# A change to a kernel

A Trainium2 kernel in raw Bass. Each change is traced through the code before it is run; then its result is given, and at the end why.

## The inputs

From the reference program:

~~~python
kernel_name = 'mk_macaron_d2_jaxref_r8_c3f962'
~~~

The reference program's inputs, by name, type and shape:

~~~text
L0_attn_x: float32 [16, 256, 128]
L0_attn_norm1_w: float32 [128]
L0_attn_Wx: float32 [128, 128]
L0_attn_Wy: float32 [128, 128]
L0_attn_conv_w: float32 [4, 128]
L0_attn_conv_b: float32 [128]
L0_attn_Wi: float32 [128, 128]
L0_attn_Wa: float32 [128, 128]
L0_attn_lam: float32 [128]
L0_attn_Wo: float32 [128, 128]
L0_attn_norm2_w: float32 [128]
L0_attn_Wg: float32 [128, 512]
L0_attn_Wu: float32 [128, 512]
L0_attn_Wd: float32 [512, 128]
L0_ffn_weight_q: int8 [128, 128]
L0_ffn_weight_scale: float32 [128]
L0_ffn_bias: float32 [128]
L1_attn_Wq: float32 [128, 128]
L1_attn_bq: float32 [128]
L1_attn_Wk: float32 [128, 128]
L1_attn_bk: float32 [128]
L1_attn_Wv: float32 [128, 128]
L1_attn_bv: float32 [128]
L1_attn_Wg: float32 [128, 128]
L1_attn_bg: float32 [128]
L1_attn_Wo: float32 [128, 128]
L1_attn_bo: float32 [128]
L1_ffn_Wg_s: float32 [256, 128]
L1_ffn_Wu_s: float32 [256, 128]
L1_ffn_Wd_s: float32 [128, 256]
L1_ffn_Wg: float32 [8, 256, 128]
L1_ffn_Wu: float32 [8, 256, 128]
L1_ffn_Wd: float32 [8, 128, 256]
L1_ffn_Wr: float32 [8, 128]
L1_ffn_rb: float32 [8]
~~~

## The kernel

This version passes the check below. Parts that the changes do not touch are left out, as marked.

~~~python
from contextlib import ExitStack
import concourse.bass as bass
from concourse import mybir
ALU = mybir.AluOpType
ACT = mybir.ActivationFunctionType
AX = mybir.AxisListType
F32 = mybir.dt.float32
BF16 = mybir.dt.bfloat16
I32 = mybir.dt.int32
U8 = mybir.dt.uint8
P = 128
B, S, D = 16, 256, 128
TOKENS = B * S
GROUP = 512
TILES = GROUP // P
GROUPS = TOKENS // GROUP
PAIRS = GROUPS // 2
SEQS = GROUP // S
HID = 512
HJ = HID // P
TAPS = 4
PAD = TAPS - 1
E_ROUTED, E_ALL, INNER = 8, 9, 256
IJ = INNER // P
SHARED = E_ROUTED
TOP_K = 2
NT = TOP_K * TOKENS // P + E_ROUTED
REGION = TOKENS + P
BLK = 4
NB = NT // BLK
LEVELS = 7
LN_EPS, RMS_EPS, Q_EPS = 1e-5, 1e-6, 1e-6
MAGIC = 1.5 * 2.0 ** 23
C_CONST = 8.0
N1W, CW0, CB, LAM, N2W, BQ, BK, BG = 0, 1, 5, 6, 7, 8, 9, 10
NCOLS = 11
R_WS, R_QB, R_BV, R_BO, R_RB = 0, P, 2 * P, 3 * P, 4 * P
NROWS = 4 * P + E_ROUTED
K_ID, K_BEFORE, K_LOWER, K_REGION, K_PAD, K_J, K_J128 = 0, P, 2 * P, 2 * P + 64, 2 * P + 72, 2 * P + 80, 2 * P + 80 + NT
NCONST = 2 * P + 80 + 2 * NT
def macaron_kernel(nc, x_in, wq64, cols_in, rows_in, l0_sq, l0_gu, l0_dn, l1_sq, moe_gu, moe_dn, moe_r,
                   consts_in, masks_in, rows_by_expert, rows_done, out):
    with ExitStack() as ctx:
        def sb(name, shape, dt=F32):
            return ctx.enter_context(nc.sbuf_tensor(name, shape, dt))
        def sem(name):
            return ctx.enter_context(nc.semaphore(name))
# ... lines 48 to 59 left out
        padidx = sb("padidx", [P, E_ROUTED], I32)
        cmp = sb("cmp", [P, NT, E_ROUTED])
        cmpt = sb("cmpt", [P, NT, E_ROUTED])
        etabf = sb("etabf", [P, NT])
        stab = sb("stab", [P, NT])
        rtabf = sb("rtabf", [P, NT])
        etab = sb("etab", [P, NB, BLK], I32)
# ... lines 67 to 82 left out
        e_gu = sb("e_gu", [P, E_ALL, 2, INNER])
        e_dn = sb("e_dn", [P, E_ALL, IJ, P])
        w_r = sb("w_r", [P, E_ROUTED])
        consts = sb("consts", [P, NCONST])
        ident = consts[:, K_ID:K_ID + P]
# ... lines 88 to 100 left out
        def two(name, shape, dt=F32):
            return [sb(f"{name}{h}", shape, dt) for h in range(2)]
# ... lines 103 to 121 left out
        xc = two("xc", [P, SEQS, S])
        bufA = two("bufA", [P, GROUP])
        bufB = two("bufB", [P, GROUP])
        bufC = two("bufC", [P, GROUP])
        bufD = two("bufD", [P, GROUP])
        bufE = two("bufE", [P, GROUP])
        h1 = two("h1", [P, TILES, P])
        ss = two("ss", [P, TILES])
        gate = two("gate", [P, HJ, GROUP])
        hid = two("hid", [P, HJ, GROUP])
        masks_wide = hid[0][:, :, :].rearrange("p j c -> p (j c)").bitcast(I32)
        at = two("at", [P, GROUP])
        across = two("across", [P, SEQS, P])
        tseg = two("tseg", [P, GROUP])
        tseg2 = two("tseg2", [P, GROUP // 2])
        probs = two("probs", [P, TILES, E_ROUTED])
        gt = two("gt", [P, TILES, E_ROUTED, E_ROUTED])
        eq = two("eq", [P, TILES, E_ROUTED, E_ROUTED])
        rank = two("rank", [P, TILES, E_ROUTED])
        chosen = two("chosen", [P, TILES, E_ROUTED], BF16)
        slot = two("slot", [P, TILES, E_ROUTED])
        slotf = two("slotf", [P, TOP_K, TILES, E_ROUTED])
        scoref = two("scoref", [P, TOP_K, TILES, E_ROUTED])
        sidx = two("sidx", [P, TOP_K * TILES], I32)
        gi = two("gi", [P, TOP_K * TILES], I32)
        sc = two("sc", [P, TOP_K * TILES])
        got = two("got", [P, TOP_K * TILES, P])
        tin = [sb(f"tin{k}", [P, P]) for k in range(BLK)]
        tout = [sb(f"tout{k}", [P, P]) for k in range(BLK)]
        tint = two("tint", [P, P])
        tsil = two("tsil", [P, INNER])
        thid = two("thid", [P, INNER])
        thidt = two("thidt", [P, IJ, P])
        bank = [ctx.enter_context(nc.psum_tensor(f"bank{i}", [P, GROUP], F32)) for i in range(8)]
        def pb(h, k):
            return bank[4 * h + k]
        s_load = sem("s_load")
        s_load2 = sem("s_load2")
# ... lines 160 to 190 left out
        s_place = sem("s_place")
        s_scat = [sem(f"s_scat{h}") for h in range(2)]
        s_tab = sem("s_tab")
        s_zero = sem("s_zero"); s_zfill = sem("s_zfill"); s_pad = sem("s_pad")
        s_sg = sem("s_sg"); s_su = sem("s_su"); s_silu = sem("s_silu"); s_sh = sem("s_sh"); s_sd = sem("s_sd")
        s_xsh = sem("s_xsh")
        s_gi = sem("s_gi"); s_sc = sem("s_sc"); s_add0 = sem("s_add0"); s_add1 = sem("s_add1")
        s_got = [sem(f"s_got{h}") for h in range(2)]
        s_in = [sem(f"s_in{k}") for k in range(BLK)]
        s_st = [sem(f"s_st{k}") for k in range(BLK)]
        s_tt = sem("s_tt"); s_ttc = sem("s_ttc"); s_tgu = sem("s_tgu"); s_tsil = sem("s_tsil")
        s_thid = sem("s_thid"); s_tht = sem("s_tht"); s_thc = sem("s_thc"); s_tdn = sem("s_tdn")
        s_tyc = sem("s_tyc")
        s_out = sem("s_out")
        LOADS = 13
        rows_done_flat = rows_done
        rows_done = rows_done.rearrange("(b k p) d -> p b k d", b=NB, k=BLK)
        def xg(i, h):
            return x[:, i, h, :].rearrange("p (t d) -> p t d", t=TILES)
        def seqs(buf):
            return buf[:, :].rearrange("p (b s) -> p b s", b=SEQS)
        def n(i, h, ph=0):
            return 2 * i + (h + 1 + GROUPS * ph)
        def tile_mm(pe, ps, lhs, rhs, w=P):
            for t in range(TILES):
                m = pe.matmul(ps[:, t * w:(t + 1) * w], lhs[:, t * P:(t + 1) * P], rhs, start=True, stop=True)
            return m
        def transposes(pe, ps, src, idn):
            for t in range(TILES):
                m = pe.transpose(ps[:, t * P:(t + 1) * P], src[:, t, :], idn)
            return m
        def ln_vector(dve, i, ph):
            for h in range(2):
# ... lines 224 to 246 left out
        def ln_gpsimd(pool, i, ph):
            for h in range(2):
                pool.wait_ge(s_mv, n(i, h, ph))
                pool.tensor_tensor(ve[h][:, :], var[h][:, :], ln_eps[:, :], ALU.add).then_inc(s_ve, 1)
                pool.wait_ge(s_ve, n(i, h, ph))
                pool.tensor_tensor(rstd[h][:, :], ve[h][:, :], neg_half[:, :], ALU.pow).then_inc(s_rstd, 1)
        def xt_tensor(pe, i, ph, k):
            for h in range(2):
                pe.wait_ge(s_xn, n(i, h, ph))
                transposes(pe, pb(h, 0), xn[h], ident).then_inc(s_xtr, 1)
        def xt_scalar(act, i, k):
            for h in range(2):
                act.wait_ge(s_xtr, n(i, h, k))
                act.activation(xt[h][:, :], pb(h, 0)[:, :], ACT.Copy).then_inc(s_xt, 1)
        block = ctx.enter_context(nc.Block())
        def quant_vector(dve, i, p, ph):
            ln_vector(dve, i, ph)
            for h in range(2):
                dve.wait_ge(s_xn, n(i, h, ph))
                dve.tensor_reduce(amax[h][:, :], xn[h][:, :, :], AX.X, ALU.max,
                                  apply_absolute_value=True).then_inc(s_amax, 1)
            for h in range(2):
                dve.wait_ge(s_amax, n(i, h, p))
# ... lines 270 to 297 left out
        def quant_gpsimd(pool, i, p, ph):
            ln_gpsimd(pool, i, ph)
            for h in range(2):
                pool.wait_ge(s_xn, n(i, h, ph))
                pool.tensor_tensor(xg(i, h), xg(i, h), half_qb[:, :, :], ALU.add).then_inc(s_qxb, 1)
        def quant_tensor(pe, i, p):
            for h in range(2):
                pe.wait_ge(s_qi, n(i, h, p))
                transposes(pe, pb(h, 0)[:, 0:GROUP // 2].bitcast(BF16), qi[h], ident_bf[:, :]).then_inc(s_qtr, 1)
            for h in range(2):
                pe.wait_ge(s_qit, n(i, h, p))
                tile_mm(pe, pb(h, 1), qit[h], wq[:, :]).then_inc(s_qy, 1)
        def quant_scalar(act, i, p):
            for h in range(2):
                act.wait_ge(s_qtr, n(i, h, p))
                act.activation(qit[h][:, :], pb(h, 0)[:, 0:GROUP // 2].bitcast(BF16), ACT.Copy).then_inc(s_qit, 1)
        def l0_vector(dve, i, ph):
            ln_vector(dve, i, ph)
# ... lines 316 to 365 left out
        def l0_gpsimd(pool, i, ph):
# ... lines 367 to 376 left out
            for h in range(2):
                pool.wait_ge(s_sig, n(i, h))
                pool.tensor_tensor(bufB[h][:, :].rearrange("p (b s) -> p b s", b=SEQS),
                                   seqs(bufB[h]), xc[h][:, :, :], ALU.mult).then_inc(s_ix, 1)
            for h in range(2):
                pool.wait_ge(s_sq, n(i, h))
                pool.wait_ge(s_ix, n(i, h))
                pool.tensor_tensor(bufB[h][:, :], bufD[h][:, :], bufB[h][:, :], ALU.mult).then_inc(s_b, 1)
            for h in range(2):
                pool.wait_ge(s_ss, n(i, h))
# ... lines 387 to 392 left out
        def l0_tensor(pe, i):
            for h in range(2):
                pe.wait_ge(s_t, n(i, h))
                transposes(pe, pb(h, 0), tt[h], ident).then_inc(s_ttr, 1)
            for h in range(2):
                pe.wait_ge(s_tx, n(i, h))
                pe.matmul(pb(h, 1)[:, :], wx_n[:, 0, :], xt[h][:, :], start=True, stop=True).then_inc(s_xb, 1)
            for h in range(2):
                pe.matmul(pb(h, 2)[:, :], wx_n[:, 1, :], xt[h][:, :], start=True, stop=True).then_inc(s_y, 1)
            for h in range(2):
                pe.wait_ge(s_conv, i * (2 * PAD) + (2 * (PAD - 1) + h + 1))
                pe.matmul(pb(h, 3)[:, :], w_sq[:, 3, :], xc[h][:, :, :], start=True, stop=True)
                pe.matmul(pb(h, 0)[:, :], w_sq[:, 2, :], xc[h][:, :, :], start=True, stop=True).then_inc(s_gates, 1)
            for h in range(2):
                pe.wait_ge(s_hy, n(i, h))
                tile_mm(pe, pb(h, 1), bufE[h], w_sq[:, 4, :]).then_inc(s_mix, 1)
            for h in range(2):
                pe.wait_ge(s_u, n(i, h))
                transposes(pe, pb(h, 3), tt[h], ident).then_inc(s_utr, 1)
            for j in range(HJ):
                for h in range(2):
# ... lines 414 to 417 left out
                    pe.matmul(pb(h, 2 * (j % 2))[:, :], wgu_n[:, 0, j * P:(j + 1) * P], xt[h][:, :],
                              start=True, stop=True).then_inc(s_fg, 1)
                    pe.matmul(pb(h, 1 + 2 * (j % 2))[:, :], wgu_n[:, 1, j * P:(j + 1) * P], xt[h][:, :],
                              start=True, stop=True).then_inc(s_fu, 1)
            for h in range(2):
                pe.wait_ge(s_hid, i * (2 * HJ) + (2 * (HJ - 1) + h + 1))
# ... lines 424 to 428 left out
        def l0_scalar(act, i):
            for h in range(2):
                act.wait_ge(s_ttr, n(i, h))
                act.activation(xt[h][:, :], pb(h, 0)[:, :], ACT.Copy).then_inc(s_tx, 1)
            for h in range(2):
                act.wait_ge(s_xb, n(i, h))
# ... lines 435 to 437 left out
            for h in range(2):
                act.wait_ge(s_gates, n(i, h))
                act.activation(bufA[h][:, :], pb(h, 3)[:, :], ACT.Sigmoid)
                act.activation(bufB[h][:, :], pb(h, 0)[:, :], ACT.Sigmoid).then_inc(s_sig, 1)
            for h in range(2):
                act.wait_ge(s_sig, n(i, h))
                act.activation(bufA[h][:, :], bufA[h][:, :], ACT.Exp, scale=decay[:, 0:1]).then_inc(s_a, 1)
            for h in range(2):
                act.wait_ge(s_om, n(i, h))
# ... lines 447 to 456 left out
            for h in range(2):
                act.wait_ge(s_utr, n(i, h))
                act.activation(xt[h][:, :], pb(h, 3)[:, :], ACT.Copy).then_inc(s_ut, 1)
            for j in range(HJ):
                for h in range(2):
                    act.wait_ge(s_fg, i * (2 * HJ) + (2 * j + h + 1))
                    act.activation(gate[h][:, j, :], pb(h, 2 * (j % 2))[:, :], ACT.Gelu_apprx_tanh).then_inc(s_gelu, 1)
        def route_vector(dve, i, p, ph):
# ... lines 465 to 470 left out
            for h in range(2):
# ... lines 472 to 474 left out
                dve.tensor_tensor(gt[h][:, :, :, :], pj, pe_, ALU.is_gt)
                dve.tensor_tensor(eq[h][:, :, :, :], pj, pe_, ALU.is_equal).then_inc(s_cmp, 1)
            for h in range(2):
                dve.wait_ge(s_cmp, n(i, h, p))
# ... lines 479 to 481 left out
            for h in range(2):
                dve.wait_ge(s_cml, n(i, h, p))
                dve.tensor_tensor(gt[h][:, :, :, :], gt[h][:, :, :, :], eq[h][:, :, :, :], ALU.add).then_inc(s_cms, 1)
            for h in range(2):
                dve.wait_ge(s_cms, n(i, h, p))
                dve.tensor_reduce(rank[h][:, :, :], gt[h][:, :, :, :], AX.X, ALU.add).then_inc(s_rank, 1)
            for h in range(2):
                dve.wait_ge(s_rank, n(i, h, p))
# ... lines 490 to 512 left out
            for j in range(IJ):
                for h in range(2):
                    dve.wait_ge(s_silu, 2 * IJ * i + (2 * j + h + 1 + GROUPS * IJ * p))
                    dve.wait_ge(s_su, 2 * IJ * i + (2 * j + h + 1 + GROUPS * IJ * p))
                    dve.tensor_tensor(hid[h][:, j, :], gate[h][:, j, :], pb(h, 3)[:, :], ALU.mult).then_inc(s_sh, 1)
            for h in range(2):
# ... lines 519 to 523 left out
        def route_gpsimd(pool, i, p, ph):
            ln_gpsimd(pool, i, ph)
            for h in range(2):
                pool.wait_ge(s_idx, n(i, h, p))
                pool.tensor_tensor(place[:, i, h, :].rearrange("p (t e) -> p t e", t=TILES), slot[h][:, :, :],
                                   region[:, None, :].to_broadcast([P, TILES, E_ROUTED]), ALU.subtract).then_inc(s_place, 1)
                for r in range(TOP_K):
                    for t in range(TILES):
                        k = r * TILES + t
                        pool.indirect_dma_start(out=rows_by_expert, out_offset=bass.IndirectOffsetOnAxis(
                            ap=sidx[h][:, k:k + 1], axis=0), in_=xn[h][:, t, :], in_offset=None).then_inc(s_scat[h], 16)
        def route_tensor(pe, i, p, ph):
# ... lines 536 to 539 left out
            def shared_up(j, h):
                if j:
                    pe.wait_ge(s_sh, 2 * IJ * i + (2 * (j - 1) + h + 1 + GROUPS * IJ * p))
                pe.matmul(pb(h, 2)[:, :], e_gu[:, SHARED, 0, j * P:(j + 1) * P], xt[h][:, :],
                          start=True, stop=True).then_inc(s_sg, 1)
                pe.matmul(pb(h, 3)[:, :], e_gu[:, SHARED, 1, j * P:(j + 1) * P], xt[h][:, :],
                          start=True, stop=True).then_inc(s_su, 1)
            shared_up(0, 0)
            shared_up(0, 1)
# ... lines 549 to 560 left out
            for h in range(2):
                pe.wait_ge(s_sh, 2 * IJ * i + (2 * (IJ - 1) + h + 1 + GROUPS * IJ * p))
                for t in range(TILES):
                    for j in range(IJ):
# ... lines 565 to 567 left out
        def route_scalar(act, i, p):
            xt_scalar(act, i, [0, 2][p])
            for h in range(2):
                act.wait_ge(s_rlb, n(i, h, p))
                act.activation(probs[h][:, :, :], probs[h][:, :, :], ACT.Sigmoid).then_inc(s_pr, 1)
            for j in range(IJ):
                for h in range(2):
                    act.wait_ge(s_sg, 2 * IJ * i + (2 * j + h + 1 + GROUPS * IJ * p))
                    act.activation(gate[h][:, j, :], pb(h, 2)[:, :], ACT.Silu).then_inc(s_silu, 1)
        TAB = 10
        def tables_vector(dve, p):
            k = [TAB * p]
            def done(ins):
                k[0] += 1
                ins.then_inc(s_tab, 1)
                dve.wait_ge(s_tab, k[0])
            def over_e(a, w):
                return a[:, None, :].to_broadcast([P, w, E_ROUTED])
            dve.wait_ge(s_slot, (GROUPS + 1) * (p + 1))
            done(dve.tensor_tensor(cnt[:, :], carry[0][:, :], region, ALU.subtract))
# ... lines 588 to 592 left out
            dve.tensor_tensor(tl[:, 2, :], cum[:, :], tiles_e[:, :], ALU.subtract)
            done(dve.tensor_tensor(cmp[:, :, :], consts[:, K_J:K_J + NT, None].to_broadcast([P, NT, E_ROUTED]),
                                   over_e(cum, NT), ALU.is_ge))
            dve.tensor_scalar(start_row[:, :], tl[:, 2, :], float(P), None, ALU.mult)
            dve.tensor_tensor(cmpt[:, :, :], cmp[:, :, :], over_e(tiles_e, NT), ALU.mult)
            dve.tensor_reduce(etab[:, :, :].rearrange("p a b -> p (a b)"), cmp[:, :, :], AX.X, ALU.add)
            done(dve.tensor_reduce(etabf[:, :], cmp[:, :, :], AX.X, ALU.add))
            dve.tensor_reduce(stab[:, :], cmpt[:, :, :], AX.X, ALU.add)
# ... lines 601 to 604 left out
            done(dve.scalar_tensor_tensor(out=rtabf[:, :], in0=etabf[:, :], scalar=float(REGION),
                                          in1=consts[:, K_J128:K_J128 + NT], op0=ALU.mult, op1=ALU.add))
            dve.scalar_tensor_tensor(out=rtab[:, :, :].rearrange("p a b -> p (a b)"), in0=stab[:, :], scalar=-float(P),
                                     in1=rtabf[:, :], op0=ALU.mult, op1=ALU.add)
            done(dve.tensor_tensor(comp2[:, :, :, :],
                                   first2[:, :, :, :].rearrange("p a h (r c) -> p (a h) r c", r=TOP_K),
                                   comp[:, :, None, :].to_broadcast([P, PAIRS * 2, TOP_K, TILES * E_ROUTED]), ALU.mult))
            done(dve.tensor_reduce(gidx[:, :, :, :].rearrange("p a h k -> p (a h k)"),
                                   comp2[:, :, :, :].rearrange("p g r (t e) -> p (g r t) e", e=E_ROUTED), AX.X, ALU.add))
        def pad_gpsimd(pool, p):
            pool.wait_ge(s_tab, TAB * p + 2)
            for e in range(E_ROUTED):
                pool.indirect_dma_start(out=rows_by_expert, out_offset=bass.IndirectOffsetOnAxis(
                    ap=padidx[:, e:e + 1], axis=0), in_=zeros[:, 0:P], in_offset=None).then_inc(s_pad, 16)
        def lag(i, k, d):
            b, kk = (i, k - d) if k >= d else (i - 1, k - d + BLK)
            if isinstance(i, int) and not 0 <= b < NB:
                return None
            return b, kk
        def cnt_at(b, k, p, back=0):
            if isinstance(b, int):
                v = BLK * b + k + 1 - back + NT * p
                return v if v > 0 else None
            return b * BLK + (k + 1 - back + NT * p)
        def wait_tiles(eng, s, v):
            if v is not None:
                eng.wait_ge(s, v)
        def over_blocks(eng, block_of):
            block_of(0)
            with eng.Fori(1, NB) as i:
                block_of(i)
            block_of(NB)
        def experts_sync(sp_, p):
            sp_.wait_ge(s_scat[0], 16 * TOP_K * TILES * PAIRS * (p + 1))
            sp_.wait_ge(s_scat[1], 16 * TOP_K * TILES * PAIRS * (p + 1))
            sp_.wait_ge(s_pad, 16 * E_ROUTED * (p + 1))
            sp_.wait_ge(s_tab, TAB * (p + 1))
            def block_of(i):
                for k in range(BLK):
                    if isinstance(i, int) and i >= NB:
                        continue
                    row = sp_.value_load(rtab[0:1, i, k:k + 1], min_val=0, max_val=E_ROUTED * REGION + (E_ROUTED - 1) * P)
                    v = cnt_at(i, k, p, BLK)
                    wait_tiles(sp_, s_tt, v)
                    sp_.dma_start(tin[k][:, :], rows_by_expert[bass.ds(row, P), :]).then_inc(s_in[k], 16)
            over_blocks(sp_, block_of)
        def experts_tensor(pe, p):
            def transpose_in(b, k):
                pe.wait_ge(s_in[k], b * 16 + 16 * (1 + NB * p))
                wait_tiles(pe, s_ttc, cnt_at(b, k, p, 2))
                pe.transpose(bank[2 + k % 2][:, 0:P], tin[k][:, :], ident).then_inc(s_tt, 1)
            def up(b, k):
                e = pe.value_load(etab[0:1, b, k:k + 1], min_val=0, max_val=E_ROUTED)
                wait_tiles(pe, s_ttc, cnt_at(b, k, p))
                wait_tiles(pe, s_thid, cnt_at(b, k, p, 2))
                pe.matmul(bank[k % 2][:, :], tint[k % 2][:, :],
                          e_gu[:, e, :, :].rearrange("p a n -> p (a n)"), start=True, stop=True).then_inc(s_tgu, 1)
            def transpose_hidden(b, k):
                wait_tiles(pe, s_thid, cnt_at(b, k, p))
                wait_tiles(pe, s_thc, cnt_at(b, k, p, 2))
                for j in range(IJ):
                    m = pe.transpose(bank[4 + k % 2][:, j * P:(j + 1) * P], thid[k % 2][:, j * P:(j + 1) * P], ident)
                m.then_inc(s_tht, 1)
            def down(b, k):
                e = pe.value_load(etab[0:1, b, k:k + 1], min_val=0, max_val=E_ROUTED)
                wait_tiles(pe, s_thc, cnt_at(b, k, p))
                wait_tiles(pe, s_tyc, cnt_at(b, k, p, 2))
                for j in range(IJ):
                    m = pe.matmul(bank[6 + k % 2][:, 0:P], thidt[k % 2][:, j, :], e_dn[:, e, j, :],
                                  start=(j == 0), stop=(j == IJ - 1))
                m.then_inc(s_tdn, 1)
            pe.wait_ge(s_tab, TAB * (p + 1))
            pe.wait_ge(s_xsh, GROUPS * (p + 1))
            def block_of(i):
                for k in range(BLK):
                    for d, stage in enumerate((transpose_in, up, transpose_hidden, down)):
                        at_ = lag(i, k, d)
                        if at_:
                            stage(*at_)
            over_blocks(pe, block_of)
        def experts_scalar(act, p):
            def silu(b, k):
                wait_tiles(act, s_tgu, cnt_at(b, k, p))
                wait_tiles(act, s_thid, cnt_at(b, k, p, 2))
                act.activation(tsil[k % 2][:, :], bank[k % 2][:, 0:INNER], ACT.Silu).then_inc(s_tsil, 1)
            def copy_hidden(b, k):
                wait_tiles(act, s_tht, cnt_at(b, k, p))
                wait_tiles(act, s_tdn, cnt_at(b, k, p, 2))
                act.activation(thidt[k % 2][:, :, :], bank[4 + k % 2][:, 0:INNER].rearrange("p (j c) -> p j c", j=IJ),
                               ACT.Copy).then_inc(s_thc, 1)
            def store(b, k):
                wait_tiles(act, s_tyc, cnt_at(b, k, p))
                act.dma_start(rows_done[:, b, k, :], tout[k][:, :]).then_inc(s_st[k], 16)
            def block_of(i):
                for k in range(BLK):
                    for d, stage in ((1, silu), (2, copy_hidden), (4, store)):
                        at_ = lag(i, k, d)
                        if at_:
                            stage(*at_)
            over_blocks(act, block_of)
        def experts_vector(dve, p):
            def copy_in(b, k):
                wait_tiles(dve, s_tt, cnt_at(b, k, p))
                wait_tiles(dve, s_tgu, cnt_at(b, k, p, 2))
                dve.tensor_copy(tint[k % 2][:, :], bank[2 + k % 2][:, 0:P]).then_inc(s_ttc, 1)
            def hidden(b, k):
                wait_tiles(dve, s_tsil, cnt_at(b, k, p))
                wait_tiles(dve, s_tht, cnt_at(b, k, p, 2))
                dve.tensor_tensor(thid[k % 2][:, :], tsil[k % 2][:, :], bank[k % 2][:, INNER:2 * INNER],
                                  ALU.mult).then_inc(s_thid, 1)
            def copy_out(b, k):
                wait_tiles(dve, s_tdn, cnt_at(b, k, p))
                if not (isinstance(b, int) and b == 0 and p == 0):
                    dve.wait_ge(s_st[k], b * 16 + 16 * NB * p)
                dve.tensor_copy(tout[k][:, :], bank[6 + k % 2][:, 0:P]).then_inc(s_tyc, 1)
            def block_of(i):
                for k in range(BLK):
                    for d, stage in ((0, copy_in), (1, hidden), (3, copy_out)):
                        at_ = lag(i, k, d)
                        if at_:
                            stage(*at_)
            over_blocks(dve, block_of)
        def fetch_vector(dve, i, p, after=None):
            for h in range(2):
                if after is not None:
                    dve.wait_ge(s_add1, n(after, h))
                dve.tensor_copy(gi[h][:, :], gidx[:, i, h, :]).then_inc(s_gi, 1)
        def fetch_gpsimd(pool, i, p):
            for h in range(2):
                pool.wait_ge(s_gi, n(i, h, p))
                pool.tensor_tensor(sc[h][:, :], score[:, i, h, :], half8[:, :], ALU.mult).then_inc(s_sc, 1)
                for k in range(TOP_K * TILES):
                    pool.indirect_dma_start(out=got[h][:, k, :], out_offset=None, in_=rows_done_flat,
                                            in_offset=bass.IndirectOffsetOnAxis(ap=gi[h][:, k:k + 1], axis=0)
                                            ).then_inc(s_got[h], 16)
        def stored(pool, p):
            for k in range(BLK):
                pool.wait_ge(s_st[k], 16 * NB * (p + 1))
        def combine_vector(dve, i, p):
            for r in range(TOP_K):
                for h in range(2):
                    if r == 0:
                        dve.wait_ge(s_sc, n(i, h, p))
                        dve.wait_ge(s_got[h], 16 * TOP_K * TILES * (i + (1 + PAIRS * p)))
                    else:
                        dve.wait_ge(s_add0, n(i, h, p))
                    for t in range(TILES):
                        k = r * TILES + t
                        m = dve.scalar_tensor_tensor(out=xg(i, h)[:, t, :], in0=got[h][:, k, :], scalar=sc[h][:, k:k + 1],
                                                     in1=xg(i, h)[:, t, :], op0=ALU.mult, op1=ALU.add)
                    m.then_inc(s_add1 if r else s_add0, 1)
        COPIES = LEVELS + 1
        def halves(buf, w):
            return buf[:, :].rearrange("p (b two r) -> p b two r", two=2, r=w)
        def gla_vector(dve, i, ph):
            ln_vector(dve, i, ph)
# ... lines 761 to 765 left out
            for h in range(2):
                dve.wait_ge(s_qk, n(i, h))
                dve.tensor_tensor(bufA[h][:, :], bufD[h][:, :], tseg[h][:, :], ALU.mult).then_inc(s_q0, 1)
            for lv in range(LEVELS):
                w = 1 << lv
# ... lines 771 to 804 left out
        def gla_gpsimd(pool, i, ph):
            ln_gpsimd(pool, i, ph)
            for h in range(2):
                pool.wait_ge(s_xn, n(i, h, ph))
                pool.tensor_tensor(xg(i, h), xg(i, h), rows[:, None, R_BO:R_BO + P].to_broadcast([P, TILES, P]),
                                   ALU.add).then_inc(s_xbo, 1)
        def gla_tensor(pe, i, ph):
            xt_tensor(pe, i, ph, 1)
            for h in range(2):
                pe.wait_ge(s_xt, n(i, h, 1))
                pe.matmul(pb(h, 1)[:, :], a_sq[:, 0, :], xt[h][:, :], start=True, stop=True)
                pe.matmul(pb(h, 2)[:, :], a_sq[:, 1, :], xt[h][:, :], start=True, stop=True)
                pe.matmul(pb(h, 3)[:, :], a_sq[:, 3, :], xt[h][:, :], start=True, stop=True).then_inc(s_qkg, 1)
                tile_mm(pe, pb(h, 0), xt[h], a_sq[:, 2, :]).then_inc(s_v, 1)
            for h in range(2):
# ... lines 820 to 856 left out
        def gla_scalar(act, i):
# ... lines 858 to 863 left out
            for h in range(2):
                act.wait_ge(s_cross, n(i, h))
                act.activation(across[h][:, :, :], pb(h, 0)[:, 0:SEQS * P].rearrange("p (b c) -> p b c", b=SEQS),
                               ACT.Copy).then_inc(s_cc, 1)
            for h in range(2):
                act.wait_ge(s_o, n(i, h))
                act.activation(bufE[h][:, :], pb(h, 1)[:, :], ACT.Copy).then_inc(s_oc, 1)
        @block.sync
        def _(sp_):
            for g in range(PAIRS):
                sp_.dma_start(x[:, g, :, :], x_in[:, g, :, :]).then_inc(s_load, 16)
            for dst, src in ((cols, cols_in), (rows, rows_in), (consts, consts_in)):
                sp_.dma_start(dst[:, :], src).then_inc(s_load, 16)
            sp_.dma_start(wq_int[:, :, :], wq64.bitcast(I32).rearrange("p (n w) -> p n w", w=2)).then_inc(s_load, 16)
            sp_.dma_start(masks_wide, masks_in).then_inc(s_load, 16)
            sp_.dma_start(w_sq[:, :, :], l0_sq).then_inc(s_load, 16)
            sp_.dma_start(w_gu[:, :, :], l0_gu).then_inc(s_load, 16)
            sp_.dma_start(w_dn[:, :, :], l0_dn).then_inc(s_load, 16)
            sp_.dma_start(w_r[:, :], moe_r).then_inc(s_load, 16)
            sp_.dma_start(a_sq[:, :, :], l1_sq).then_inc(s_load2, 16)
            sp_.dma_start(e_gu[:, :, :, :], moe_gu).then_inc(s_load2, 16)
            sp_.dma_start(e_dn[:, :, :, :], moe_dn).then_inc(s_load2, 16)
            sp_.wait_ge(s_zero, 1)
            for e in range(E_ROUTED):
                first = E_ROUTED * REGION + e * P
                sp_.dma_start(rows_by_expert[first:first + P, :], zeros[:, :]).then_inc(s_zfill, 16)
            sp_.wait_ge(s_zfill, 16 * E_ROUTED)
            experts_sync(sp_, 0)
            experts_sync(sp_, 1)
            sp_.wait_ge(s_add1, GROUPS * 2)
            sp_.dma_start(out, x[:, :, :, :]).then_inc(s_out, 16)
            sp_.wait_ge(s_out, 16)
        @block.vector
        def _(dve):
            for h in range(2):
                dve.memset(at[h][:, :], 0.0)
                dve.memset(xp[h][:, :, 0:PAD], 0.0)
            dve.wait_ge(s_load, 16 * LOADS)
            dve.tensor_copy(wq[:, :], wq_int[:, :, 0])
            dve.tensor_copy(ident_bf[:, :], ident)
            dve.tensor_copy(masks[:, :], masks_wide)
            dve.tensor_copy(before_bf[:, :], consts[:, K_BEFORE:K_BEFORE + P])
            for t in range(TILES):
                dve.tensor_scalar(half_ws[:, t, :], rows[:, R_WS:R_WS + P], 0.5, None, ALU.mult)
                dve.tensor_scalar(half_qb[:, t, :], rows[:, R_QB:R_QB + P], 0.5, None, ALU.mult)
            dve.tensor_scalar(wx_n[:, :, :], w_sq[:, 0:2, :], cols[:, N1W:N1W + 1], None, ALU.mult)
            dve.tensor_scalar(wgu_n[:, :, :], w_gu[:, :, :], cols[:, N2W:N2W + 1], None, ALU.mult).then_inc(s_const, 1)
            dve.wait_ge(s_act_const, 1)
            dve.tensor_scalar(sp[:, 3:4], cols[:, LAM:LAM + 1], 0.0, sp[:, 2:3], ALU.max, ALU.add).then_inc(s_const, 1)
            dve.wait_ge(s_const, 2)
            dve.tensor_scalar(decay[:, :], sp[:, 3:4], -C_CONST, None, ALU.mult).then_inc(s_const, 1)
            with dve.Fori(0, PAIRS) as i:
                quant_vector(dve, i, 0, 0)
            dve.wait_ge(s_x, GROUPS)
            with dve.Fori(0, PAIRS) as i:
                l0_vector(dve, i, 1)
            dve.wait_ge(s_x, 2 * GROUPS)
            with dve.Fori(0, PAIRS) as i:
                quant_vector(dve, i, 1, 2)
            dve.wait_ge(s_x, 3 * GROUPS)
            dve.tensor_copy(carry[0][:, :], region).then_inc(s_slot, 1)
            with dve.Fori(0, PAIRS) as i:
                route_vector(dve, i, 0, 3)
            tables_vector(dve, 0)
            experts_vector(dve, 0)
            fetch_vector(dve, 0, 0)
            def recurrence(i, more):
                combine_vector(dve, i, 0)
                if more:
                    fetch_vector(dve, i + 1, 0, after=i)
                else:
                    dve.wait_ge(s_add1, n(i, 1))
                gla_vector(dve, i, 4)
            with dve.Fori(0, PAIRS - 1) as i:
                recurrence(i, True)
            recurrence(PAIRS - 1, False)
            dve.wait_ge(s_tab, TAB)
            dve.wait_ge(s_x, 4 * GROUPS)
            dve.tensor_copy(carry[0][:, :], region).then_inc(s_slot, 1)
            with dve.Fori(0, PAIRS) as i:
                route_vector(dve, i, 1, 5)
            tables_vector(dve, 1)
            experts_vector(dve, 1)
            with dve.Fori(0, PAIRS) as i:
                fetch_vector(dve, i, 1)
                combine_vector(dve, i, 1)
        @block.gpsimd
        def _(pool):
            pool.memset(zeros[:, :], 0.0).then_inc(s_zero, 1)
            pool.memset(ones8[:, :], 1.0)
            pool.memset(half8[:, :], 0.5)
            pool.memset(ones_bf[:, :], 1.0)
            pool.memset(ln_eps[:, :], LN_EPS)
            pool.memset(rms_eps[:, :], RMS_EPS)
            pool.memset(neg_half[:, :], -0.5).then_inc(s_pool_const, 1)
            pool.wait_ge(s_pool_const, 1)
            pool.wait_ge(s_const, 1)
            with pool.Fori(0, PAIRS) as i:
                quant_gpsimd(pool, i, 0, 0)
            with pool.Fori(0, PAIRS) as i:
                l0_gpsimd(pool, i, 1)
            with pool.Fori(0, PAIRS) as i:
                quant_gpsimd(pool, i, 1, 2)
            with pool.Fori(0, PAIRS) as i:
                route_gpsimd(pool, i, 0, 3)
            pad_gpsimd(pool, 0)
            stored(pool, 0)
            fetch_gpsimd(pool, 0, 0)
            with pool.Fori(0, PAIRS - 1) as i:
                fetch_gpsimd(pool, i + 1, 0)
                gla_gpsimd(pool, i, 4)
            gla_gpsimd(pool, PAIRS - 1, 4)
            with pool.Fori(0, PAIRS) as i:
                route_gpsimd(pool, i, 1, 5)
            pad_gpsimd(pool, 1)
            stored(pool, 1)
            with pool.Fori(0, PAIRS) as i:
                fetch_gpsimd(pool, i, 1)
        @block.tensor
        def _(pe):
            pe.wait_ge(s_const, 1)
            with pe.Fori(0, PAIRS) as i:
                quant_tensor(pe, i, 0)
            with pe.Fori(0, PAIRS) as i:
                l0_tensor(pe, i)
            with pe.Fori(0, PAIRS) as i:
                quant_tensor(pe, i, 1)
            pe.wait_ge(s_load2, 48)
            with pe.Fori(0, PAIRS) as i:
                route_tensor(pe, i, 0, 3)
            experts_tensor(pe, 0)
            with pe.Fori(0, PAIRS) as i:
                gla_tensor(pe, i, 4)
            with pe.Fori(0, PAIRS) as i:
                route_tensor(pe, i, 1, 5)
            experts_tensor(pe, 1)
        @block.scalar
        def _(act):
            act.wait_ge(s_load, 16 * LOADS)
            act.activation(sp[:, 0:1], cols[:, LAM:LAM + 1], ACT.Abs).then_inc(s_act_sp, 1)
            act.wait_ge(s_act_sp, 1)
            act.activation(sp[:, 1:2], sp[:, 0:1], ACT.Exp, scale=-1.0).then_inc(s_act_sp, 1)
            act.wait_ge(s_act_sp, 2)
            act.activation(sp[:, 2:3], sp[:, 1:2], ACT.Ln, bias=1.0).then_inc(s_act_const, 1)
            act.wait_ge(s_const, 3)
            with act.Fori(0, PAIRS) as i:
                quant_scalar(act, i, 0)
            with act.Fori(0, PAIRS) as i:
                l0_scalar(act, i)
            with act.Fori(0, PAIRS) as i:
                quant_scalar(act, i, 1)
            with act.Fori(0, PAIRS) as i:
                route_scalar(act, i, 0)
            experts_scalar(act, 0)
            with act.Fori(0, PAIRS) as i:
                gla_scalar(act, i)
            with act.Fori(0, PAIRS) as i:
                route_scalar(act, i, 1)
            experts_scalar(act, 1)
def kernel(**inputs):
# ... lines 1024 to 1028 left out
    def across(*vectors):
        return c(np.broadcast_to(np.concatenate(vectors)[None, :], (P, sum(len(a) for a in vectors))))
    def tokens(a):
        return a.reshape(PAIRS, 2, TILES, P, D).transpose(3, 0, 1, 2, 4).reshape(P, PAIRS, 2, GROUP)
    gate_up = np.stack([np.concatenate([v["L1_ffn_Wg"], v["L1_ffn_Wg_s"][None]]),
                        np.concatenate([v["L1_ffn_Wu"], v["L1_ffn_Wu_s"][None]])], axis=1)
    down = np.concatenate([v["L1_ffn_Wd"], v["L1_ffn_Wd_s"][None]])
    row = np.arange(P)[:, None]
    levels = []
    for lv in range(LEVELS - 1):
        w = 1 << lv
        col = np.arange(64)[None, :] // w
        levels.append(np.tile((row // w == 2 * col), (1, TILES)))
    levels.append(np.tile(row == np.arange(P)[None, :], (1, TILES)))
    masks = np.concatenate(levels, axis=1).astype(np.int32)
    ee = np.arange(E_ROUTED)
    region = np.tile(ee * REGION, (P, 1))
    consts = np.concatenate([np.eye(P), row < np.arange(P)[None, :],
                             np.tile((ee[None, :] < ee[:, None]).reshape(1, -1), (P, 1)),
                             region, region + row, np.tile(np.arange(NT), (P, 1)),
                             np.tile(np.arange(NT) * P, (P, 1))], axis=1).astype(np.float32)
# ... lines 1050 to 1067 left out
    for name, a in arrays.items():
        feed[name] = c(a)
        args.append(nc.dram_tensor(name, a.shape, mybir.dt.from_np(a.dtype), kind="ExternalInput").ap())
    args.append(nc.dram_tensor("rows_by_expert", ((E_ROUTED + 1) * REGION, D), F32, kind="Internal").ap())
    args.append(nc.dram_tensor("rows_done", (NT * P, D), F32, kind="Internal").ap())
    args.append(nc.dram_tensor("out", (P, PAIRS, 2, GROUP), F32, kind="ExternalOutput").ap())
# ... lines 1074 to 1078 left out
~~~

## The check

Each version is built for the chip and then run in the instruction-level simulator with its race detector on. The run must end, and the outputs must be finite and agree with the reference within bounds. A version can fail by a data race, a semaphore race, a deadlock, NaN or inf, wrong values, a read of memory that it has not written, or a refusal by the build. The simulator fills memory that was never written with NaN and refuses most reads of bytes that still belong to an earlier tile.

## Change 1, to the kernel above

~~~diff
--- before.py
+++ after.py
@@ -26,7 +26,8 @@
 TOP_K = 2
 NT = TOP_K * TOKENS // P + E_ROUTED
 REGION = TOKENS + P
-BLK = 4
+BLK = 8
+OUT_RING = 4
 NB = NT // BLK
 LEVELS = 7
 LN_EPS, RMS_EPS, Q_EPS = 1e-5, 1e-6, 1e-6
@@ -135,8 +136,8 @@
         tseg = two("tseg", [P, GROUP])
         tseg2 = two("tseg2", [P, GROUP // 2])
         probs = two("probs", [P, TILES, E_ROUTED])
-        gt = two("gt", [P, TILES, E_ROUTED, E_ROUTED])
-        eq = two("eq", [P, TILES, E_ROUTED, E_ROUTED])
+        gt = [bufA[h][:, 0:256].rearrange("p (t e j) -> p t e j", t=TILES, e=E_ROUTED) for h in range(2)]
+        eq = [bufB[h][:, 0:256].rearrange("p (t e j) -> p t e j", t=TILES, e=E_ROUTED) for h in range(2)]
         rank = two("rank", [P, TILES, E_ROUTED])
         chosen = two("chosen", [P, TILES, E_ROUTED], BF16)
         slot = two("slot", [P, TILES, E_ROUTED])
@@ -147,7 +148,7 @@
         sc = two("sc", [P, TOP_K * TILES])
         got = two("got", [P, TOP_K * TILES, P])
         tin = [sb(f"tin{k}", [P, P]) for k in range(BLK)]
-        tout = [sb(f"tout{k}", [P, P]) for k in range(BLK)]
+        tout = [sb(f"tout{k}", [P, P]) for k in range(OUT_RING)]
         tint = two("tint", [P, P])
         tsil = two("tsil", [P, INNER])
         thid = two("thid", [P, INNER])
@@ -197,7 +198,7 @@
         s_gi = sem("s_gi"); s_sc = sem("s_sc"); s_add0 = sem("s_add0"); s_add1 = sem("s_add1")
         s_got = [sem(f"s_got{h}") for h in range(2)]
         s_in = [sem(f"s_in{k}") for k in range(BLK)]
-        s_st = [sem(f"s_st{k}") for k in range(BLK)]
+        s_st = [sem(f"s_st{k}") for k in range(OUT_RING)]
         s_tt = sem("s_tt"); s_ttc = sem("s_ttc"); s_tgu = sem("s_tgu"); s_tsil = sem("s_tsil")
         s_thid = sem("s_thid"); s_tht = sem("s_tht"); s_thc = sem("s_thc"); s_tdn = sem("s_tdn")
         s_tyc = sem("s_tyc")
@@ -616,24 +617,25 @@
             for e in range(E_ROUTED):
                 pool.indirect_dma_start(out=rows_by_expert, out_offset=bass.IndirectOffsetOnAxis(
                     ap=padidx[:, e:e + 1], axis=0), in_=zeros[:, 0:P], in_offset=None).then_inc(s_pad, 16)
+        AHEAD = {"s_thid": 1, "s_thc": 2, "s_tht": 1, "s_tyc": 3, "s_tsil": 1, "s_tdn": 3}
         def lag(i, k, d):
             b, kk = (i, k - d) if k >= d else (i - 1, k - d + BLK)
             if isinstance(i, int) and not 0 <= b < NB:
                 return None
             return b, kk
-        def cnt_at(b, k, p, back=0):
-            if isinstance(b, int):
-                v = BLK * b + k + 1 - back + NT * p
-                return v if v > 0 else None
-            return b * BLK + (k + 1 - back + NT * p)
-        def wait_tiles(eng, s, v):
-            if v is not None:
-                eng.wait_ge(s, v)
+        def step_value(eng, i, k, c):
+            v = i * BLK + (k + c)
+            return v if isinstance(v, int) else eng.snap(v)
         def over_blocks(eng, block_of):
             block_of(0)
             with eng.Fori(1, NB) as i:
                 block_of(i)
             block_of(NB)
+        def stages(i, k, *lagged):
+            for d, stage in lagged:
+                where = lag(i, k, d)
+                if where:
+                    stage(*where)
         def experts_sync(sp_, p):
             sp_.wait_ge(s_scat[0], 16 * TOP_K * TILES * PAIRS * (p + 1))
             sp_.wait_ge(s_scat[1], 16 * TOP_K * TILES * PAIRS * (p + 1))
@@ -644,85 +646,79 @@
                     if isinstance(i, int) and i >= NB:
                         continue
                     row = sp_.value_load(rtab[0:1, i, k:k + 1], min_val=0, max_val=E_ROUTED * REGION + (E_ROUTED - 1) * P)
-                    v = cnt_at(i, k, p, BLK)
-                    wait_tiles(sp_, s_tt, v)
+                    if not (isinstance(i, int) and i == 0 and p == 0):
+                        sp_.wait_ge(s_tt, i * BLK + (k + 1 - BLK + NT * p))
                     sp_.dma_start(tin[k][:, :], rows_by_expert[bass.ds(row, P), :]).then_inc(s_in[k], 16)
             over_blocks(sp_, block_of)
         def experts_tensor(pe, p):
-            def transpose_in(b, k):
-                pe.wait_ge(s_in[k], b * 16 + 16 * (1 + NB * p))
-                wait_tiles(pe, s_ttc, cnt_at(b, k, p, 2))
-                pe.transpose(bank[2 + k % 2][:, 0:P], tin[k][:, :], ident).then_inc(s_tt, 1)
-            def up(b, k):
-                e = pe.value_load(etab[0:1, b, k:k + 1], min_val=0, max_val=E_ROUTED)
-                wait_tiles(pe, s_ttc, cnt_at(b, k, p))
-                wait_tiles(pe, s_thid, cnt_at(b, k, p, 2))
-                pe.matmul(bank[k % 2][:, :], tint[k % 2][:, :],
-                          e_gu[:, e, :, :].rearrange("p a n -> p (a n)"), start=True, stop=True).then_inc(s_tgu, 1)
-            def transpose_hidden(b, k):
-                wait_tiles(pe, s_thid, cnt_at(b, k, p))
-                wait_tiles(pe, s_thc, cnt_at(b, k, p, 2))
-                for j in range(IJ):
-                    m = pe.transpose(bank[4 + k % 2][:, j * P:(j + 1) * P], thid[k % 2][:, j * P:(j + 1) * P], ident)
-                m.then_inc(s_tht, 1)
-            def down(b, k):
-                e = pe.value_load(etab[0:1, b, k:k + 1], min_val=0, max_val=E_ROUTED)
-                wait_tiles(pe, s_thc, cnt_at(b, k, p))
-                wait_tiles(pe, s_tyc, cnt_at(b, k, p, 2))
-                for j in range(IJ):
-                    m = pe.matmul(bank[6 + k % 2][:, 0:P], thidt[k % 2][:, j, :], e_dn[:, e, j, :],
-                                  start=(j == 0), stop=(j == IJ - 1))
-                m.then_inc(s_tdn, 1)
             pe.wait_ge(s_tab, TAB * (p + 1))
             pe.wait_ge(s_xsh, GROUPS * (p + 1))
             def block_of(i):
+                loaded = i * 16 + 16 * (1 + NB * p)
+                loaded = loaded if isinstance(i, int) else pe.snap(loaded)
+                experts = {}
+                def expert(b, k):
+                    if (b is i, k) not in experts:
+                        experts[b is i, k] = pe.value_load(etab[0:1, b, k:k + 1], min_val=0, max_val=E_ROUTED)
+                    return experts[b is i, k]
                 for k in range(BLK):
-                    for d, stage in enumerate((transpose_in, up, transpose_hidden, down)):
-                        at_ = lag(i, k, d)
-                        if at_:
-                            stage(*at_)
+                    v = step_value(pe, i, k, NT * p)
+                    def transpose_in(b, kk):
+                        pe.wait_ge(s_in[kk], loaded)
+                        pe.transpose(bank[2 + kk % 2][:, 0:P], tin[kk][:, :], ident).then_inc(s_tt, 1)
+                    def up(b, kk):
+                        e = expert(b, kk)
+                        pe.wait_ge(s_ttc, v)
+                        pe.matmul(bank[kk % 2][:, :], tint[kk % 2][:, :],
+                                  e_gu[:, e, :, :].rearrange("p a n -> p (a n)"), start=True, stop=True).then_inc(s_tgu, 1)
+                    def transpose_hidden(b, kk):
+                        pe.wait_ge(s_thid, v)
+                        for j in range(IJ):
+                            m = pe.transpose(bank[4 + kk % 2][:, j * P:(j + 1) * P], thid[kk % 2][:, j * P:(j + 1) * P], ident)
+                        m.then_inc(s_tht, 1)
+                    def down(b, kk):
+                        e = expert(b, kk)
+                        pe.wait_ge(s_thc, v)
+                        for j in range(IJ):
+                            m = pe.matmul(bank[6 + kk % 2][:, 0:P], thidt[kk % 2][:, j, :], e_dn[:, e, j, :],
+                                          start=(j == 0), stop=(j == IJ - 1))
+                        m.then_inc(s_tdn, 1)
+                    stages(i, k, (0, transpose_in), (1, up), (2, transpose_hidden), (3, down))
             over_blocks(pe, block_of)
         def experts_scalar(act, p):
-            def silu(b, k):
-                wait_tiles(act, s_tgu, cnt_at(b, k, p))
-                wait_tiles(act, s_thid, cnt_at(b, k, p, 2))
-                act.activation(tsil[k % 2][:, :], bank[k % 2][:, 0:INNER], ACT.Silu).then_inc(s_tsil, 1)
-            def copy_hidden(b, k):
-                wait_tiles(act, s_tht, cnt_at(b, k, p))
-                wait_tiles(act, s_tdn, cnt_at(b, k, p, 2))
-                act.activation(thidt[k % 2][:, :, :], bank[4 + k % 2][:, 0:INNER].rearrange("p (j c) -> p j c", j=IJ),
-                               ACT.Copy).then_inc(s_thc, 1)
-            def store(b, k):
-                wait_tiles(act, s_tyc, cnt_at(b, k, p))
-                act.dma_start(rows_done[:, b, k, :], tout[k][:, :]).then_inc(s_st[k], 16)
             def block_of(i):
                 for k in range(BLK):
-                    for d, stage in ((1, silu), (2, copy_hidden), (4, store)):
-                        at_ = lag(i, k, d)
-                        if at_:
-                            stage(*at_)
+                    v = step_value(act, i, k, NT * p)
+                    def silu(b, kk):
+                        act.wait_ge(s_tgu, v)
+                        act.activation(tsil[kk % 2][:, :], bank[kk % 2][:, 0:INNER], ACT.Silu).then_inc(s_tsil, 1)
+                    def copy_hidden(b, kk):
+                        act.wait_ge(s_tht, v)
+                        act.activation(thidt[kk % 2][:, :, :], bank[4 + kk % 2][:, 0:INNER].rearrange("p (j c) -> p j c", j=IJ),
+                                       ACT.Copy).then_inc(s_thc, 1)
+                    def store(b, kk):
+                        act.wait_ge(s_tyc, v)
+                        act.dma_start(rows_done[:, b, kk, :], tout[kk % OUT_RING][:, :]).then_inc(s_st[kk % OUT_RING], 16)
+                    stages(i, k, (1, silu), (2, copy_hidden), (4, store))
             over_blocks(act, block_of)
         def experts_vector(dve, p):
-            def copy_in(b, k):
-                wait_tiles(dve, s_tt, cnt_at(b, k, p))
-                wait_tiles(dve, s_tgu, cnt_at(b, k, p, 2))
-                dve.tensor_copy(tint[k % 2][:, :], bank[2 + k % 2][:, 0:P]).then_inc(s_ttc, 1)
-            def hidden(b, k):
-                wait_tiles(dve, s_tsil, cnt_at(b, k, p))
-                wait_tiles(dve, s_tht, cnt_at(b, k, p, 2))
-                dve.tensor_tensor(thid[k % 2][:, :], tsil[k % 2][:, :], bank[k % 2][:, INNER:2 * INNER],
-                                  ALU.mult).then_inc(s_thid, 1)
-            def copy_out(b, k):
-                wait_tiles(dve, s_tdn, cnt_at(b, k, p))
-                if not (isinstance(b, int) and b == 0 and p == 0):
-                    dve.wait_ge(s_st[k], b * 16 + 16 * NB * p)
-                dve.tensor_copy(tout[k][:, :], bank[6 + k % 2][:, 0:P]).then_inc(s_tyc, 1)
             def block_of(i):
                 for k in range(BLK):
-                    for d, stage in ((0, copy_in), (1, hidden), (3, copy_out)):
-                        at_ = lag(i, k, d)
-                        if at_:
-                            stage(*at_)
+                    v = step_value(dve, i, k, NT * p + 1)
+                    def copy_in(b, kk):
+                        dve.wait_ge(s_tt, v)
+                        dve.tensor_copy(tint[kk % 2][:, :], bank[2 + kk % 2][:, 0:P]).then_inc(s_ttc, 1)
+                    def hidden(b, kk):
+                        dve.wait_ge(s_tsil, v)
+                        dve.tensor_tensor(thid[kk % 2][:, :], tsil[kk % 2][:, :], bank[kk % 2][:, INNER:2 * INNER],
+                                          ALU.mult).then_inc(s_thid, 1)
+                    def copy_out(b, kk):
+                        dve.wait_ge(s_tdn, v)
+                        turns = BLK // OUT_RING
+                        if not (isinstance(b, int) and b == 0 and p == 0 and kk < OUT_RING):
+                            dve.wait_ge(s_st[kk % OUT_RING], b * (16 * turns) + 16 * (kk // OUT_RING + turns * NB * p))
+                        dve.tensor_copy(tout[kk % OUT_RING][:, :], bank[6 + kk % 2][:, 0:P]).then_inc(s_tyc, 1)
+                    stages(i, k, (0, copy_in), (1, hidden), (3, copy_out))
             over_blocks(dve, block_of)
         def fetch_vector(dve, i, p, after=None):
             for h in range(2):
@@ -738,8 +734,8 @@
                                             in_offset=bass.IndirectOffsetOnAxis(ap=gi[h][:, k:k + 1], axis=0)
                                             ).then_inc(s_got[h], 16)
         def stored(pool, p):
-            for k in range(BLK):
-                pool.wait_ge(s_st[k], 16 * NB * (p + 1))
+            for k in range(OUT_RING):
+                pool.wait_ge(s_st[k], 16 * (NT // OUT_RING) * (p + 1))
         def combine_vector(dve, i, p):
             for r in range(TOP_K):
                 for h in range(2):
@@ -895,6 +891,8 @@
             sp_.wait_ge(s_out, 16)
         @block.vector
         def _(dve):
+            dve.sem_inc(s_thid, AHEAD["s_thid"])
+            dve.sem_inc(s_tyc, AHEAD["s_tyc"])
             for h in range(2):
                 dve.memset(at[h][:, :], 0.0)
                 dve.memset(xp[h][:, :, 0:PAD], 0.0)
@@ -981,6 +979,8 @@
                 fetch_gpsimd(pool, i, 1)
         @block.tensor
         def _(pe):
+            pe.sem_inc(s_tht, AHEAD["s_tht"])
+            pe.sem_inc(s_tdn, AHEAD["s_tdn"])
             pe.wait_ge(s_const, 1)
             with pe.Fori(0, PAIRS) as i:
                 quant_tensor(pe, i, 0)
@@ -999,6 +999,8 @@
             experts_tensor(pe, 1)
         @block.scalar
         def _(act):
+            act.sem_inc(s_thc, AHEAD["s_thc"])
+            act.sem_inc(s_tsil, AHEAD["s_tsil"])
             act.wait_ge(s_load, 16 * LOADS)
             act.activation(sp[:, 0:1], cols[:, LAM:LAM + 1], ACT.Abs).then_inc(s_act_sp, 1)
             act.wait_ge(s_act_sp, 1)
~~~

### Trace

1. Hunks in order.
- `BLK` 4 to 8, new `OUT_RING = 4`; `NB` follows.
- `gt`, `eq` become views of `bufA`, `bufB`.
- `tout` and `s_st` get four slots, `tin` and `s_in` eight.
- `AHEAD` and `step_value` replace `cnt_at` and `wait_tiles`; `stages` is added.
- `experts_sync`: the wait on `s_tt` is respelled.
- `experts_tensor`: one wait per stage; the slot-reuse waits (`back=2`) on `s_ttc`, `s_thid`, `s_thc`, `s_tyc` go; experts are cached per block.
- `experts_scalar`: reuse waits on `s_thid`, `s_tdn` go. `experts_vector`: those on `s_tgu`, `s_tht` go; `s_st` arithmetic is new.
- `stored` counts over four slots.
- Six `sem_inc` lines are added at the starts of vector, tensor and scalar.

2. Counts. NT = 2*4096/128 + 8 = 72, so NB = 9 and 9*8 = 72 exactly. `etab` and the store view are still 72 tiles. Space per partition: `tin` grows by 4*512 = 2048 bytes, while `gt` and `eq` release 4*1024 = 4096. Space shrinks.

3. Do the views fit? TILES*8*8 = 256 columns of 512, so the shape is right. DVE writes them. Other users of `bufA`/`bufB` in the routing phase would be in `route_vector` and `ln_vector`, which are partly left out; the printed users belong to l0 and gla, and the vector queue has `dve.wait_ge(s_x, 3 * GROUPS)` and `s_x, 4 * GROUPS` before routing. Nothing printed contradicts the alias.

4. Do the offsets match? Let t = 8i + k, pass 0. PE step t runs `transpose_in`(t), `up`(t-1), `transpose_hidden`(t-2), `down`(t-3), with v = t.
- `up`: `s_ttc` >= t means tiles 0..t-1 copied. Correct.
- `transpose_hidden`: `s_thid` starts at 1, so >= t means t-1 tiles, through t-2. Correct.
- `down`: `s_thc` starts at 2, so t-2 tiles, through t-3. Correct.
- ACT: `s_tgu` >= t gives `up`(t-1); `s_tht` starts at 1, gives t-2; `s_tyc` starts at 3, gives tile t-4, the one stored.
- DVE, v = t+1: `s_tt` gives t; `s_tsil` (1 ahead) gives t-1; `s_tdn` (3 ahead) gives t-3.
For pass 1 all shift by 72. Each offset is incremented by the same engine that later increments that semaphore. The producer waits hold at t = 0..3, at a middle step 36 and in the drain 72..75.

5. Output ring. `copy_out` of tile 8b+kk waits for `b * 32 + 16 * (kk // 4 + 18 * p)`: earlier stores in that slot are 2b + kk//4, plus 18 per pass. Tile 4 at DVE step 7 waits `s_st[0]` >= 16, the store of tile 0, issued at ACT step 4 on `s_tyc` >= 4, which `copy_out`(0) gives at DVE step 3. No cycle. `stored` waits 16*18*(p+1), correct. Two stores on one `s_st` are never in flight together, since the next `copy_out` waits for the former store.

6. Input ring and loads. `s_tt` >= 8i+k+1-8+72p frees `tin[k]`; at i = 1, k = 0 this is 1. `loaded` = 16*(i+1+9p), and `transpose_in` always has b equal to i. The cache key `(b is i, k)` separates the current and the previous block, and lives one block. Sound.

7. Removed reuse waits, one by one, in steady state.
- `bank[2+k%2]`: `transpose_in`(t) needs `copy_in`(t-2). `up` at step t-1 waited `s_ttc` >= t-1. Closed.
- `bank[k%2]`: `up`(t-1) needs `hidden`(t-3). `transpose_hidden` at step t-1 waited `s_thid` >= t-1. Closed; `hidden` itself follows `silu`.
- `bank[4+k%2]`: `transpose_hidden`(t-2) needs `copy_hidden`(t-4), waited by `down` at step t-1. Closed.
- `tint`: `copy_in`(t) needs `up`(t-2) done; it waits `s_tt` of `transpose_in`(t), later on PE, and the Trainium skill page on TensorE states that matmuls complete in program order. Closed.
- `tsil`: `silu`(t-1) needs `hidden`(t-3); its `s_tgu` comes from `up`(t-1), after the PE waited for that tile. Closed.
- `thid`: `hidden`(t-1) needs `transpose_hidden`(t-3), PE step t-1; `silu`(t-1) follows `up`(t-1) at PE step t. Closed, the drain included.
- `thidt`: `copy_hidden`(t-2) needs `down`(t-4), PE step t-1, before `transpose_hidden`(t-2) at step t. Closed.

8. The remaining one: `bank[6+k%2]`. `down`(t-3) needs `copy_out`(t-5), DVE step t-2. While `up` runs, PE step t waits `s_ttc` >= t, i.e. `copy_in`(t-1) of DVE step t-1, which follows step t-2 on that queue. Closed for t <= 72, where the last `up` runs.

9. Does the drain keep that order? In `block_of(9)`:
- t = 73: `transpose_hidden`(71) waits `s_thid` >= 73, from `hidden`(71) at DVE step 72. `down`(70) needs `copy_out`(68), DVE step 71, earlier. Closed.
- t = 74: only `down`(71) remains, with kk = 7, bank 7, waiting `s_thc` >= 74. It needs `copy_out`(69), kk = 5, also bank 7, at DVE step 72.
DVE step 72 runs `hidden`(71) and then `copy_out`(69), by `(1, hidden), (3, copy_out)`. The PE knows of DVE only up to `hidden`(71), so the copy is one instruction too late.

10. Could ACT carry the order? `s_thc` = 74 comes from `copy_hidden`(71) at ACT step 73. Before it, ACT step 72 stored tile 68 on `s_tyc` >= 72, which covers only `copy_out`(68). The store of tile 69, waiting `s_tyc` >= 73, comes after `copy_hidden`(71) in the same step. So no path runs from `copy_out`(69) to `down`(71). The removed `s_tyc` wait with `back=2` was that path.

11. Size of the window. `copy_out`(69) may also stand on `s_st[1]`, while PE transposes, ACT copies and PE starts `down`(71). Usually the copy would finish first, so values may be right. The read and the matmul write of bank 7, partitions 0-127, columns 0-127 remain unordered. The Trainium skill page on PSUM asks for a semaphore guard per bank and quadrant. This tail occurs in both passes.

12. Weighing. Ring counts, offsets and the other reuse orders hold, and no deadlock appears. Routing aliases rest partly on lines left out. The finding is a write-after-read on bank 7 at the last tile of pass 0 between the DVE copy of tile 69 and the `down` of tile 71; a detector that follows semaphores is expected to report it. Forecast: a data race.

Verdict before the run: it fails with a data race (chance of passing: 14 in 100).

### Result

The version failed with a data race.

~~~text
PsumBankConflict: PSUM bank conflict (core 0): PE WRITE(bank7) and the earlier DVE READ(bank7) both use PSUM bank 7, partitions 0-31, and nothing orders them: the earlier instruction is DVE instruction #1245 and engine PE is only synchronized with DVE instructions through #1244.
Prior Instruction I-1630 : DVE TensorCopy wait:S[s_st1]>=272 out=[dt.float32@tout1_set:[[128, 128], [1, 128]]] in=[dt.float32@bank7_set:[[512, 128], [1, 128]]]  update:S[s_tyc]++1
Current Instruction I-4304 :  PE Matmult out=[dt.float32@bank7_set:[[512, 128], [1, 128]]] in=[dt.float32@e_dn_set:R[PE_tmp_4302][[2304, 128], [1, 128]], dt.float32@thidt1_set:[[256, 128], [1, 128]]] start_tensor_calc=True stop_tensor_calc=False tile_size=(128, 128) tile_position=(0, 0) 
~~~

## Trying a fix

Steps 9 and 10 found this fault. The DVE line's `s_st1` >= 272 is 8*32 + 16, so #1245 is `copy_out`(69); #1244 is `hidden`(71). The PE Matmult is `down`(71) on bank 7. Dropping `s_tyc` from `down` caused it; `down` must wait for it in the drain.

~~~diff
--- before.py
+++ after.py
@@ -680,4 +680,6 @@
                         e = expert(b, kk)
                         pe.wait_ge(s_thc, v)
+                        if isinstance(i, int) and i == NB:
+                            pe.wait_ge(s_tyc, v - 1)
                         for j in range(IJ):
                             m = pe.matmul(bank[6 + kk % 2][:, 0:P], thidt[kk % 2][:, j, :], e_dn[:, e, j, :],
~~~

`s_tyc` starts at 3, so at t = 74 the new wait for 73 covers 70 copies, through tile 69; pass 1 adds 72 to both sides. `copy_out`(69) needs `down`(69), an older store and, ahead of it on its queue, `hidden`(71), none of which needs `down`(71), so no cycle arises. The waits at 72 and 73 are already implied. No space changes. The remaining risk is a fault in pass 1, likely one in the `gt` and `eq` views, whose users are partly left out. Chance of passing: 88 in 100.

The patched version passed the check.

The run confirms that ordering `down` after the copies in the drain cures the fault. The new wait runs three times per pass; at steps 72 and 73 it repeats order that other waits already give, so only the one at step 74 adds any. It gives up the overlap of `down`(71) with `copy_out`(69), which the first kernel did not allow either. The printed lines show no other place to mend. The patched version was not run on a chip.

## Why change 1 failed

The deciding rule is that two engines which use one PSUM bank and quadrant must be ordered; it stands in the message and in the Trainium skill page on PSUM. Before the change, `wait_tiles(pe, s_tyc, cnt_at(b, k, p, 2))` gave that order for every tile with an earlier copy out of the same bank in the expert loop, the drain included. By that page the hardware does not arbitrate and colliding reads mostly return wrong data, so on a chip the copy of tile 69 can come out wrong if the two overlap (not run).

The trace in hindsight. The forecast was right, by the real cause. Steps 8, 9 and 10 decided it: step 8 limited the order carried by `up` to "t <= 72", step 9 followed the drain past that limit, and step 10 closed the path through ACT. All three hold.

Step 3 rested on left-out lines; the patched version keeps the aliases of `gt` and `eq` and passes, which settles that doubt for the simulator only. The claim in step 11 for both passes follows from the code, but the failing run stopped in pass 0. The `NT * p` in `v` makes the patched wait cover pass 1.

To carry over. When a slot-reuse wait is dropped because another stage's wait implies it, check the pipeline's drain, where that other stage no longer runs, and compare the order of instructions within the step of the engine that is waited for: a wait met by one instruction says nothing of the next one on that queue.
